# A change to a kernel

A Trainium2 kernel in raw Bass. Each change is traced through the code before it is run; then its result is given, and at the end why.

## The inputs

From the reference program:

~~~python
kernel_name = 'mk_adaln_d2_jaxref_r8_de1c9b'
~~~

The reference program's inputs, by name, type and shape:

~~~text
L0_attn_x: float32 [2, 1024, 256]
L0_attn_w_qkv: float32 [256, 768]
L0_attn_w_out: float32 [256, 256]
L0_ffn_wq_gate: int32 [704, 256]
L0_ffn_s_gate: float32 [704]
L0_ffn_wq_up: int32 [704, 256]
L0_ffn_s_up: float32 [704]
L0_ffn_wq_down: int32 [256, 704]
L0_ffn_s_down: float32 [256]
L0_c: float32 [2, 256]
L0_wmod: float32 [256, 1536]
L1_attn_q_w: float32 [256, 256]
L1_attn_kv_w: float32 [128, 256]
L1_attn_c_w: float32 [256, 256]
L1_ffn_w_gate_up: float32 [2048, 256]
L1_ffn_w_proj: float32 [256, 1024]
L1_c: float32 [2, 256]
L1_wmod: float32 [256, 1536]
~~~

## The kernel

This version passes the check below. Parts that the changes do not touch are left out, as marked.

~~~python
import struct
from contextlib import ExitStack
import concourse.bass as bass
from concourse import mybir
F32 = mybir.dt.float32
BF16 = mybir.dt.bfloat16
I32 = mybir.dt.int32
ACT = mybir.ActivationFunctionType
ALU = mybir.AluOpType
AXIS_X = mybir.AxisListType.X
P = 128
B, T, D = 2, 1024, 256
TOK = B * T
NT = TOK // P
TILE = 512
NTILE = TOK // TILE
KT = TILE // P
CH = D // P
HEADS, DK = 16, 16
KV_HEADS = 4
GROUP = 4
GROUPS = HEADS // GROUP
UNITS = B * GROUPS
QH = T // TILE
# ... lines 25 to 29 left out
TERNARY_GROUP = 64
LN_EPS = 1e-5
RMS_EPS = 2.0 ** -23
PARTS = 3
Q_PART = [0, 0, 0, 1, 1, 2]
K_PART = [0, 1, 2, 0, 1, 0]
TERMS = len(Q_PART)
M_ROW = TERMS * DK
KROWS = M_ROW + PARTS
SLOTS = 3
MASKED = -1e30
SA, CA, GA, SB, CB, GB = range(6)
def bf16_value(x):
    bits = struct.unpack("<I", struct.pack("<f", x))[0]
    bits = (bits + 0x7FFF + ((bits >> 16) & 1)) & 0xFFFF0000
    return struct.unpack("<f", struct.pack("<I", bits))[0]
class Own:
    def __init__(self, eng, sem):
        self.eng, self.sem, self.n = eng, sem, 0
    def step(self, ins):
        self.n += 1
        ins.then_inc(self.sem, 1)
        self.eng.wait_ge(self.sem, self.n)
def exp_steps():
    out, diagonals = [], 0
    for half in range(QH):
        for j in range(KT * (half + 1)):
            on = j >= KT * half
            out.append((half, j, P * max(j - KT * half, 0), on, diagonals))
            diagonals += on
    return out
STEPS = exp_steps()
NSTEP = len(STEPS)
NDIAG = sum(s[3] for s in STEPS)
def max_tasks():
    out = []
    for half in range(QH):
        tasks = []
        for q in range(KT):
            n = min(GROUP, KT // (q + 1))
            tasks += [("tail", half, q, list(range(h, h + n))) for h in range(0, GROUP, n)]
            if half:
                tasks += [("full", half, q, [h]) for h in range(GROUP)]
        out.append(tasks)
    first, second = out
    return first + second[:2] + [("turn", 0)] + second[2:] + [("turn", 1)]
TASKS = max_tasks()
NTASK = len(TASKS)
assert NTASK % 2 == 0
LAST_OF_HALF = [max(i for i, t in enumerate(TASKS) if t[0] != "turn" and t[1] == h) for h in range(QH)]
TURN_OF_HALF = [i for i, t in enumerate(TASKS) if t[0] == "turn"]
def task_schedule():
    width = [TILE - s[2] for s in STEPS]
    done, out = 0, []
    for k in range(NSTEP):
        upto = min(NTASK - 1, -(-NTASK * sum(width[:k + 1]) // sum(width)))
        out.append(list(range(done, upto)))
        done = upto
    out[-1].append(NTASK - 1)
    return out
SCHEDULE = task_schedule()
PV_LAG = 2
RING = 3
assert NSTEP % RING == 0
COPY_AT, TURN_AT = {2: 1, KT + 2: 0}, {4: 1, KT + 4: 0}
LOOPS = (UNITS - 2) // SLOTS
assert LOOPS * SLOTS == UNITS - 2
MC = [5, 6]
NMC = sum(MC)
def adaln_two_layers(nc, x, w_qkv, w_out, gateT, upT, downT, s_gate, s_up, s_down, cT0, wmod0,
                     q_wT, kv_wT, c_wT, guT, projT, cT1, wmod1, rope_cos, rope_sin, out):
    with ExitStack() as ctx:
        nc.disable_value_cache = True
        def sem(name):
            return ctx.enter_context(nc.semaphore(name))
        def sb(name, shape, dt=F32):
            return ctx.enter_context(nc.sbuf_tensor(name, shape, dt))
        def carve(arena, at, shape, dt):
            n = 1
            for s in shape:
# ... lines 110 to 122 left out
        ident = sb("ident", [P, P])
        identb = sb("identb", [P, P], BF16)
        causal = sb("causal", [P, GROUP, P], BF16)
# ... lines 126 to 140 left out
        vbuf = sb("vbuf", [P, 2 * KT, GROUP, 2 * DK])
# ... lines 142 to 144 left out
        accs = sb("accs", [P, QH, TILE])
        mraw = sb("mraw", [P, 2, GROUP, 2 * KT])
        negm = sb("negm", [P, QH, GROUP, KT])
# ... lines 148 to 150 left out
        qs = carve(qs_a, 0, [SLOTS, QH, GROUP, TILE], BF16)
        ks = carve(ks_a, 0, [SLOTS, GROUP, T], BF16)
# ... lines 153 to 183 left out
        ps = ctx.enter_context(nc.psum_tensor("ps", [P, 8, TILE], F32))
        qd = nc.dram_tensor("q_parts", [2, PARTS, D, TOK], BF16, kind="Internal").ap()
        kd = nc.dram_tensor("k_parts", [2, PARTS, D, TOK], BF16, kind="Internal").ap()
# ... lines 187 to 197 left out
        S = []
        for L in range(2):
            names = {}
            for n in ("p_xn p_tr p_hT q_mm q_ev q_free q_hi q_rest q_parts v_mm v_ev qr_sw qr_cos "
                      "ld mr0 mr1 mx_mm mx_red mc sx ex dg pv vb ac tq rcs nq0 nq1 "
                      "o_tr o_hT y_mm y_add f_xn f_tr f_hT hp_hi hp_rest hp_ready gu_mm sil gmul "
                      "g_hi g_rest g_parts sqs ssum d_mm d_add d_t w_conv").split():
                names[n] = sem(f"{n}_{L}")
            names["q_out"] = [sem(f"q_out{u}_{L}") for u in range(4)]
            S.append(names)
        QU = [4, 3]
        def barrier(eng, k):
            eng.drain().then_inc(phase_end, 1)
            eng.wait_ge(phase_end, 5 * (k + 1))
        block = ctx.enter_context(nc.Block())
        @block.sync
        def _(sp):
            def chunks(w):
                return w.rearrange("(k p) n -> p k n", p=P)
# ... lines 217 to 235 left out
            for L in range(2):
# ... lines 237 to 265 left out
                LOADED = TERMS * (QH + 1) * 16
                def rows_out(unit, slot):
                    for half in range(QH):
                        sp.wait_ge(s["mc"], NMC * unit + MC[0] + half * MC[1])
                        for part in range(PARTS):
                            sp.dma_start(qs[M_ROW + part:M_ROW + part + 1, bass.ds(slot, 1), half]
                                         .rearrange("p o h q -> p (o h q)").rearrange("p (a q) -> p a q", q=P),
                                         mpart[:, half, part, :]).then_inc(s[f"mr{half}"], 16)
# ... lines 274 to 304 left out
        def _(pe):
# ... lines 306 to 330 left out
            def turn(s, ph, n, src):
                if ph != "o":
                    pe.wait_ge(s[ph + "_xn"], n + 1)
                if n >= 1:
                    pe.wait_ge(s[ph + "_hT"], CH * n)
                for c in range(CH):
                    for k in range(KT):
                        mm = pe.transpose(ps[:, c, P * k:P * (k + 1)], src(n, k)[:, P * c:P * (c + 1)], ident[:, :])
                mm.then_inc(s[ph + "_tr"], 1)
            def project(L, n):
                s, w = S[L], (w0, w1)[L]
                pe.wait_ge(s["p_hT"], CH * (n + 1))
                for u in range(QU[L]):
# ... lines 344 to 346 left out
                    for k in range(CH):
                        mm = pe.matmul(ps[0:rows, 2 + u, :], w[:, k, P * u:P * u + rows], hT[:, n % 2, k, :],
                                       start=(k == 0), stop=(k == CH - 1))
                    mm.then_inc(s["q_mm"], 1)
                v_at, v_n = (2 * D, D) if L == 0 else (D + KV_HEADS * DK, KV_HEADS * DK)
                for j in range(2):
                    if n >= 1:
                        pe.wait_ge(s["v_ev"], 2 * (n - 1) + j + 1)
                    for t in range(2):
                        for k in range(CH):
                            mm = pe.matmul(ps[:, 6 + j, t * D:t * D + v_n],
                                           hT[:, n % 2, k, P * (2 * j + t):P * (2 * j + t + 1)],
                                           w[:, k, v_at:v_at + v_n], start=(k == 0), stop=(k == CH - 1))
                    mm.then_inc(s["v_mm"], 1)
            def max_task(L, unit, slot, i):
                s, what = S[L], TASKS[i]
                bank = 2 + i % 2
                if not (isinstance(unit, int) and unit == 0 and i < 2):
                    pe.wait_ge(s["mx_red"], NTASK * unit + i - 1)
                if what[0] == "turn":
                    half = what[1]
                    pe.wait_ge(s["mc"], NMC * unit + (1 if half == 0 else MC[0] + 2))
                    mm = pe.transpose(ps[0:GROUP * KT, bank, 0:P],
                                      negm[:, half].rearrange("p h q -> p (h q)"), ident[:, :])
                else:
                    kind, half, q, heads = what
                    n = P * (q + 1) if kind == "tail" else TILE
                    at = half * TILE if kind == "tail" else 0
                    for j, h in enumerate(heads):
                        mm = pe.matmul(ps[:, bank, n * j:n * (j + 1)],
                                       qs[0:M_ROW, slot, half, h, P * q:P * (q + 1)],
                                       ks[0:M_ROW, slot, 0 if L else h, at:at + n],
                                       start=(j == 0), stop=(kind == "full"), skip_group_check=True)
                    if kind == "tail":
                        for j, h in enumerate(heads):
                            mm = pe.matmul(ps[:, bank, n * (j + 1) - P:n * (j + 1)], identb[:, :], causal[:, 0, :],
                                           start=False, stop=True, skip_group_check=True)
                mm.then_inc(s["mx_mm"], 1)
            def scores(L, unit, slot, k, pair):
                s = S[L]
                half, j, off, _, _ = STEPS[k]
                pe.wait_ge(s["ex"], 2 * NSTEP * unit + 2 * k + pair + 1)
                for h in (2 * pair, 2 * pair + 1):
                    mm = pe.matmul(ps[:, 4 + h, 0:TILE - off], ks[0:KROWS, slot, 0 if L else h, P * j:P * (j + 1)],
                                   qs[0:KROWS, slot, half, h, off:TILE], start=True, stop=True)
                mm.then_inc(s["sx"], 1)
            def values(L, unit, k):
                s = S[L]
                half, j, off, diagonal, d = STEPS[k]
                pe.wait_ge(s["ex"], 2 * NSTEP * unit + 2 * k + 2 + 2)
                if diagonal:
                    pe.wait_ge(s["dg"], 2 * NDIAG * unit + 2 * d + 2)
                if j == 0:
                    pe.wait_ge(s[f"nq{half}"], unit + 1)
                if k == 0:
                    pe.wait_ge(s["vb"], 2 * unit + 1)
                if half == 1 and j == KT:
                    pe.wait_ge(s["vb"], 2 * unit + 2)
                for h in range(GROUP):
                    mm = pe.matmul(ps[2 * DK * h:2 * DK * (h + 1), half, off:TILE], vbuf[:, j, 0 if L else h, :],
                                   prob[:, k % RING, h, 0:TILE - off],
                                   start=(j == 0), stop=(j == KT * (half + 1) - 1))
                mm.then_inc(s["pv"], 1)
            def turn_out(L, unit, half):
                s = S[L]
                pe.wait_ge(s["ac"], 2 * unit + half + 1)
                for k in range(KT):
                    mm = pe.transpose(ps[:, half, P * k:P * (k + 1)], accs[:, half, P * k:P * (k + 1)], ident[:, :])
                mm.then_inc(s["tq"], 1)
            def attend(L, unit, slot, first=False, last=False):
                s = S[L]
                if not last:
                    pe.wait_ge(s["ld"], TERMS * (QH + 1) * 16 * (unit + 2))
                for k in range(NSTEP):
                    half, j = STEPS[k][:2]
                    tasks = [] if last else SCHEDULE[k]
                    cut = [(len(tasks) * i + 1) // 3 for i in range(4)]
                    if j == 0:
                        pe.wait_ge(s[f"mr{half}"], PARTS * 16 * (unit + 1))
                    if k in TURN_AT and not (first and TURN_AT[k]):
                        turn_out(L, unit - TURN_AT[k], TURN_AT[k])
                    for part in range(3):
                        if part == 1:
                            if k >= PV_LAG:
                                values(L, unit, k - PV_LAG)
                            elif not first:
                                values(L, unit - 1, NSTEP + k - PV_LAG)
                        else:
                            scores(L, unit, slot, k, part // 2)
                        for i in tasks[cut[part]:cut[part + 1]]:
                            max_task(L, unit + 1, (slot + 1) % SLOTS, i)
                if last:
                    for k in range(NSTEP - PV_LAG, NSTEP):
                        values(L, unit, k)
                    turn_out(L, unit, 1)
            def out_project(L, n):
                s = S[L]
                pe.wait_ge(s["o_hT"], CH * (n + 1))
                for j in range(2):
                    if n >= 1:
                        pe.wait_ge(s["y_add"], 2 * (n - 1) + j + 1)
                    for t in range(2):
                        for k in range(CH):
                            mm = pe.matmul(ps[:, 2 + j, t * D:(t + 1) * D],
                                           hT[:, n % 2, k, P * (2 * j + t):P * (2 * j + t + 1)],
                                           wo[:, L, n // 2, k, :], start=(k == 0), stop=(k == CH - 1))
                    mm.then_inc(s["y_mm"], 1)
            RG = [C0, C1 + 1]
            def gate_up(L, n, c):
# ... lines 456 to 484 left out
            def down(L, n):
# ... lines 486 to 490 left out
                for j in range(2):
                    if n >= 1:
                        pe.wait_ge(s["d_add" if L == 0 else "d_t"], (2 if L == 0 else KT) * (n - 1) + (j + 1 if L == 0 else 2 * j + 2))
                    for t in range(2):
# ... lines 495 to 500 left out
                        else:
                            for c in range(C1):
                                for part in range(PARTS):
                                    mm = pe.matmul(o, gp[:, part, c, tok], wp1[:, c, :],
                                                   start=(c == 0 and part == 0),
                                                   stop=(c == C1 - 1 and part == PARTS - 1))
                    mm.then_inc(s["d_mm"], 1)
            for L in range(2):
                s = S[L]
# ... lines 510 to 514 left out
                barrier(pe, 1 + 4 * L)
                pe.wait_ge(s["ld"], TERMS * (QH + 1) * 16)
                for i in range(NTASK):
                    max_task(L, 0, 0, i)
                attend(L, 0, 0, first=True)
                with pe.Fori(0, LOOPS) as i:
                    for r in range(SLOTS):
# ... lines 522 to 551 left out
        def _(act):
# ... lines 553 to 580 left out
            def pieces(L, n):
# ... lines 582 to 590 left out
                for j in range(2):
                    act.wait_ge(s["v_mm"], 2 * n + j + 1)
                    act.activation(vall[:, KT * n + 2 * j:KT * n + 2 * j + 2, 0:v_n],
                                   ps[:, 6 + j, :].rearrange("p (t d) -> p t d", t=2)[:, :, 0:v_n],
                                   ACT.Copy).then_inc(s["v_ev"], 1)
            def exps(L, unit, first=False):
                s = S[L]
                for k in range(NSTEP):
                    half, j, off, _, _ = STEPS[k]
                    for pair in range(2):
                        act.wait_ge(s["sx"], 2 * NSTEP * unit + 2 * k + pair + 1)
                        if pair == 0:
                            act.wait_ge(s["pv"], NSTEP * unit + k + 1)
                        act.activation(prob[:, k % RING, 2 * pair:2 * pair + 2, 0:TILE - off],
                                       ps[:, 4 + 2 * pair:6 + 2 * pair, 0:TILE - off], ACT.Exp).then_inc(s["ex"], 1)
                    if k in COPY_AT and not (first and COPY_AT[k]):
                        copy_out(s, unit - COPY_AT[k], COPY_AT[k])
            def copy_out(s, unit, half):
                act.wait_ge(s["pv"], NSTEP * unit + (NSTEP if half else KT) + RING)
                act.activation(accs[:, half, :], ps[:, half, :], ACT.Copy).then_inc(s["ac"], 1)
            def silus(L, n):
                s = S[L]
                R = [C0, C1 + 1][L]
                for c in range([C0, C1][L]):
                    i = R * n + c
                    bank = 2 + 2 * (i % 2)
                    m = [C0, C1][L] * n + c
                    act.wait_ge(s["gu_mm"], i + 1)
                    if m >= 2:
                        act.wait_ge(s["gmul"], (i - 1) if c >= 2 or L == 0 else R * (n - 1) + C1 - 1 + c)
                    if L == 0:
                        act.activation(sl[:, m % 2, :], ps[:, bank, :], ACT.Silu,
                                       scale=sgu[:, 0, c:c + 1]).then_inc(s["sil"], 1)
                    else:
                        act.activation(sl[:, m % 2, :], ps[:, bank, :], ACT.Silu).then_inc(s["sil"], 1)
                        if c >= 1:
                            square(L, n, c - 1)
                        if c == 4 and n + 1 < NTILE:
                            features(L, "f", n + 1, 2)
                if L:
                    square(L, n, C1 - 1)
            def square(L, n, c):
                s, m = S[L], C1 * n + c
                act.wait_ge(s["gmul"], (C1 + 1) * n + c + 1)
                if m >= 2:
                    act.wait_ge(s["ssum"], m - 1)
                act.activation(sq[:, m % 2, :], hh[:, m % 2, :], ACT.Square).then_inc(s["sqs"], 1)
# ... lines 638 to 662 left out
        def _(dve):
            own = Own(dve, dve_own)
            def rsqrt(v, y, t):
                own.step(dve.tensor_scalar(y.bitcast(I32), v.bitcast(I32), -0.5, float(0x5F3759DF), ALU.mult, ALU.add))
                for _ in range(3):
                    own.step(dve.tensor_tensor(t, y, y, ALU.mult))
                    own.step(dve.scalar_tensor_tensor(out=t, in0=t, scalar=-0.5, in1=v, op0=ALU.mult, op1=ALU.mult))
                    own.step(dve.scalar_tensor_tensor(out=y, in0=t, scalar=1.5, in1=y, op0=ALU.add, op1=ALU.mult))
            def statistics(n):
                for k in range(KT):
                    ins = dve.bn_stats(st[:, 0, k, :], xres[:, KT * n + k, :])
                own.step(ins)
                for k in range(KT):
                    ins = dve.bn_aggr(mv[:, KT * n + k, :], st[:, 0, k, :])
                own.step(ins)
                r = slice(KT * n, KT * (n + 1))
                own.step(dve.tensor_scalar(rs_t[:, 0, r], mv[:, r, 1], LN_EPS, None, ALU.add))
                rsqrt(rs_t[:, 0, r], rstd[:, r], rs_t[:, 1, r])
            def normalise(s, ph, n):
                if n >= 2:
                    dve.wait_ge(s[ph + "_tr"], n - 1)
                for k in range(KT):
                    t = KT * n + k
                    ins = dve.tensor_scalar(xn[:, n % 2, k, :], xres[:, t, :], mv[:, t, 0:1], rstd[:, t:t + 1],
                                            ALU.subtract, ALU.mult)
                ins.then_inc(s[ph + "_xn"], 1)
# ... lines 689 to 716 left out
            def cast(i):
                if i >= 2:
                    dve.wait_ge(t_sign, i - 1)
                dve.tensor_copy(tern[:, 4 + i % 2, :], raw1[:, i, :]).then_inc(t_cast, 1)
# ... lines 721 to 741 left out
            def split(L, n):
                s = S[L]
                U = QU[L]
                for u in range(U):
                    rows = KV_HEADS * DK if L and u == 2 else P
                    dve.wait_ge(s["q_ev"], U * n + u + 1)
                    if n >= 1:
                        dve.wait_ge(s["q_out"][u], 16 * n)
                    if L:
                        dve.wait_ge(rope_in, 32)
                        tab = slice(TILE * (n % 2), TILE * (n % 2 + 1))
                        x_, sw = qf[0:rows, u, :], swapped[0:rows, 0, :]
                        dve.stream_shuffle(sw, x_, [i ^ 1 for i in range(32)]).then_inc(s["qr_sw"], 1)
                        dve.wait_ge(s["qr_sw"], U * n + u + 1)
                        own.step(dve.tensor_tensor(sw, sw, rope[0:rows, 1, tab], ALU.mult))
                        dve.wait_ge(s["qr_cos"], U * n + u + 1)
                        own.step(dve.tensor_tensor(x_, x_, sw, ALU.add))
                    dve.tensor_copy(qp[0:rows, u, 0, :], qf[0:rows, u, :]).then_inc(s["q_hi"], 1)
                for u in range(U):
                    rows = KV_HEADS * DK if L and u == 2 else P
                    dve.wait_ge(s["q_rest"], U * n + u + 1)
                    own.step(dve.tensor_copy(qp[0:rows, u, 1, :], qf[0:rows, u, :]))
                    dve.tensor_tensor(qp[0:rows, u, 2, :], qf[0:rows, u, :], qp[0:rows, u, 1, :],
                                      ALU.subtract).then_inc(s["q_parts"], 1)
            def max_task(L, unit, i):
                s, what = S[L], TASKS[i]
                bank = 2 + i % 2
                dve.wait_ge(s["mx_mm"], NTASK * unit + i + 1)
                if what[0] == "turn":
                    dve.tensor_copy(mrow[:, what[1], 0, :], ps[0:GROUP * KT, bank, 0:P]).then_inc(s["mx_red"], 1)
                else:
                    kind, half, q, heads = what
                    n = P * (q + 1) if kind == "tail" else TILE
                    dve.tensor_reduce(mraw[:, int(kind == "tail"), heads[0]:heads[-1] + 1, half * KT + q],
                                      ps[:, bank, 0:n * len(heads)].rearrange("p (h k) -> p h k", k=n),
                                      AXIS_X, ALU.max).then_inc(s["mx_red"], 1)
                    if i == LAST_OF_HALF[half]:
                        negate(s, unit, half, i)
                for half in range(QH):
                    turned = TURN_OF_HALF[half]
                    if i in range(turned, turned + 4):
                        row_part(s, unit, half, i - turned)
                    if half == QH - 1 and i == turned:
                        for j in range(1, 4):
                            row_part(s, unit, half, j)
            def negate(s, unit, half, i):
                tail = mraw[:, 1, :, half * KT:(half + 1) * KT]
                dve.wait_ge(s["mx_red"], NTASK * unit + i + 1)
                if half:
                    full = mraw[:, 0, :, half * KT:(half + 1) * KT]
                    dve.tensor_tensor(tail, tail, full, ALU.max).then_inc(s["mc"], 1)
                    dve.wait_ge(s["mc"], NMC * unit + MC[0] + 1)
                dve.tensor_scalar(negm[:, half, :, :], tail, -1.0, None, ALU.mult).then_inc(s["mc"], 1)
            def row_part(s, unit, half, j):
                row, rest = mrow[:, half, 0, :], mrow[:, half, 1, :]
                before = NMC * unit + MC[0] * half + half + 1
                if j == 0:
                    dve.wait_ge(s["mx_red"], NTASK * unit + TURN_OF_HALF[half] + 1)
                    if not (isinstance(unit, int) and unit == 0):
                        dve.wait_ge(s[f"mr{half}"], PARTS * 16 * unit)
                    dve.tensor_copy(mpart[:, half, 0, :], row).then_inc(s["mc"], 1)
                elif j == 1:
                    dve.wait_ge(s["mc"], before + 1)
                    dve.tensor_tensor(rest, row, mpart[:, half, 0, :], ALU.subtract).then_inc(s["mc"], 1)
                elif j == 2:
                    dve.wait_ge(s["mc"], before + 2)
                    dve.tensor_copy(mpart[:, half, 1, :], rest).then_inc(s["mc"], 1)
                else:
                    dve.wait_ge(s["mc"], before + 3)
                    dve.tensor_tensor(mpart[:, half, 2, :], rest, mpart[:, half, 1, :], ALU.subtract).then_inc(s["mc"], 1)
            def divide(L, unit, half):
                s = S[L]
                b, g = unit // GROUPS, unit % GROUPS
                o = ps[:, half, :].rearrange("p (k h e) -> p k h e", k=KT, h=GROUP)
                dve.wait_ge(s["tq"], 2 * unit + half + 1)
                dve.reciprocal(rc[:, half, :, :], o[:, :, :, DK]).then_inc(s["rcs"], 1)
                dve.wait_ge(s["rcs"], 2 * unit + half + 1)
                dve.tensor_tensor(attn[:, bass.ds(b * 2 * KT + half * KT, KT), bass.ds(g * GROUP * DK, GROUP * DK)]
                                  .rearrange("p k (h e) -> p k h e", e=DK),
                                  o[:, :, :, 0:DK],
                                  rc[:, half, :, :].unsqueeze(3).to_broadcast([P, KT, GROUP, DK]),
                                  ALU.mult).then_inc(s[f"nq{half}"], 1)
            def attend(L, unit, first=False, last=False):
                for k in range(NSTEP):
                    tasks = [] if last else SCHEDULE[k]
                    for i in tasks[:1]:
                        max_task(L, unit + 1, i)
                    if k in TURN_AT and not (first and TURN_AT[k]):
                        divide(L, unit - TURN_AT[k], TURN_AT[k])
                    for i in tasks[1:]:
                        max_task(L, unit + 1, i)
            for L in range(2):
                s = S[L]
                normalise(s, "p", 0)
# ... lines 836 to 838 left out
                    split(L, n)
                barrier(dve, 1 + 4 * L)
                for i in range(NTASK):
                    max_task(L, 0, i)
                attend(L, 0, first=True)
                with dve.Fori(1, UNITS - 1) as i:
                    attend(L, i)
                attend(L, UNITS - 1, last=True)
                divide(L, UNITS - 1, 1)
                barrier(dve, 2 + 4 * L)
                for n in range(NTILE):
                    for j in range(2):
# ... lines 851 to 871 left out
                    def add_down(n):
                        for j in range(2):
                            dve.wait_ge(s["d_mm"], 2 * n + j + 1)
                            r = xres[:, KT * n + 2 * j:KT * n + 2 * j + 2, :].rearrange("p t d -> p (t d)")
                            dve.tensor_tensor(r, ps[:, 6 + j, :], r, ALU.add).then_inc(s["d_add"], 1)
                        dve.wait_ge(s["d_add"], 2 * (n + 1))
                        statistics(n)
# ... lines 879 to 892 left out
                else:
                    def hidden_parts(n):
                        dve.wait_ge(s["f_hT"], CH * (n + 1))
                        if n >= 2:
                            dve.wait_ge(s["gu_mm"], (C1 + 1) * (n - 2) + C1)
                        dve.tensor_copy(hp[:, 0, n % 2], hT[:, n % 2]).then_inc(s["hp_hi"], 1)
                        dve.wait_ge(s["hp_rest"], n + 1)
                        own.step(dve.tensor_copy(hp[:, 1, n % 2], hr))
                        dve.tensor_tensor(hp[:, 2, n % 2], hr, hp[:, 1, n % 2], ALU.subtract).then_inc(s["hp_ready"], 1)
                    def low_parts(n, c):
                        m_ = C1 * n + c
                        dve.wait_ge(s["g_rest"], m_ + 1)
                        own.step(dve.tensor_copy(gp[:, 1, c, :], gr[:, m_ % 2, :]))
                        dve.tensor_tensor(gp[:, 2, c, :], gr[:, m_ % 2, :], gp[:, 1, c, :],
                                          ALU.subtract).then_inc(s["g_parts"], 1)
                    hidden_parts(0)
                    for n in range(NTILE):
                        if n + 1 < NTILE:
                            normalise(s, "f", n + 1)
                        for c in range(C1):
# ... lines 913 to 917 left out
                            dve.tensor_tensor(hh[:, m_ % 2, :], ps[:, 3 + 2 * (i % 2), :], sl[:, m_ % 2, :],
                                              ALU.mult).then_inc(s["gmul"], 1)
                            dve.wait_ge(s["gmul"], i + 1)
                            dve.tensor_copy(gp[:, 0, c, :], hh[:, m_ % 2, :]).then_inc(s["g_hi"], 1)
# ... lines 922 to 927 left out
                        dve.tensor_scalar(rms[:, 0, :], ps[:, 2 + 2 * (((C1 + 1) * n + C1) % 2), 0:KT],
                                          1.0 / HID1, RMS_EPS, ALU.mult, ALU.add).then_inc(s["gmul"], 1)
                        dve.wait_ge(s["gmul"], (C1 + 1) * (n + 1))
                        rsqrt(rms[:, 0, :], rms[:, 1, :], rms[:, 2, :])
                        for t in range(KT):
# ... lines 933 to 935 left out
                            dve.scalar_tensor_tensor(out=yt[:, t % 2, :], in0=ps[:, 6 + t // 2, D * (t % 2):D * (t % 2 + 1)],
                                                     scalar=rms[:, 1, t:t + 1], in1=gb[:, 1, n // 2, :],
                                                     op0=ALU.mult, op1=ALU.mult).then_inc(s["d_t"], 1)
                barrier(dve, 4 + 4 * L)
        @block.gpsimd
        def _(pool):
            own = Own(pool, pool_own)
            for L in range(2):
                pool.sem_inc(S[L]["ex"], 2)
                pool.sem_inc(S[L]["pv"], RING)
                pool.sem_inc(S[L]["nq0"], 1)
                pool.sem_inc(S[L]["nq1"], 1)
            for v, x_ in ((ident[:, :], 0.0), (identb[:, :], 0.0), (causal[:, :, :], 0.0), (gones[:, :], 0.0),
                          (ones[:, :], 1.0), (vbuf[:, :, :, :], 1.0)):
                ins = pool.memset(v, x_)
# ... lines 951 to 956 left out
            pool.affine_select(out=causal[:, :, :], in_=causal[:, :, :], compare_op=ALU.is_ge, fill=MASKED, base=0,
                               pattern=[[0, GROUP], [-1, P]], channel_multiplier=1).then_inc(consts, 1)
            pool.wait_ge(w_in, 16 * 9)
            pool.wait_ge(gates_ready, 1)
# ... lines 961 to 965 left out
            barrier(pool, 0)
            def copy_values(L, unit, part):
                b, g = unit // GROUPS, unit % GROUPS
                n = GROUP if L == 0 else 1
                pool.tensor_copy(vbuf[:, KT * part:KT * (part + 1), 0:n, 0:DK],
                                 vall[:, bass.ds(b * 2 * KT + KT * part, KT), bass.ds(g * n * DK, n * DK)]
                                 .rearrange("p k (h e) -> p k h e", e=DK)).then_inc(S[L]["vb"], 1)
            def attend(L, unit, first=False, last=False):
                s = S[L]
                for k in range(NSTEP):
                    if STEPS[k][3]:
                        for pair in range(2):
                            pool.wait_ge(s["ex"], 2 * NSTEP * unit + 2 * k + pair + 1 + 2)
                            pool.sem_inc(tick, 1)
                            v = prob[:, k % RING, 2 * pair:2 * pair + 2, 0:P]
                            pool.affine_select(out=v, in_=v, compare_op=ALU.is_ge, fill=0.0, base=0,
                                               pattern=[[0, 2], [1, P]], channel_multiplier=-1).then_inc(s["dg"], 1)
                    if k == KT - 1 and not first:
                        pool.wait_ge(s["pv"], NSTEP * unit + RING)
                        copy_values(L, unit, 1)
                    if k == NSTEP - PV_LAG and not last:
                        pool.wait_ge(s["pv"], NSTEP * unit + 2 * KT + RING)
                        copy_values(L, unit + 1, 0)
# ... lines 989 to 992 left out
                def part_of_pool(u, ready, n):
                    if U * n + u and (L and u != 1):
                        pool.wait_ge(s[ready], U * n + u)
# ... lines 996 to 1025 left out
                    def rest_of_input(n):
                        pool.wait_ge(s["hp_hi"], n + 1)
                        if n:
                            pool.wait_ge(s["hp_ready"], n)
                        pool.tensor_tensor(hr, hT[:, n % 2], hp[:, 0, n % 2], ALU.subtract).then_inc(s["hp_rest"], 1)
                    def add_out(n):
                        for t in range(KT):
                            pool.wait_ge(s["d_t"], KT * n + t + 1)
                            r = xres[:, KT * n + t, :]
                            pool.tensor_tensor(r, r, yt[:, t % 2, :], ALU.add).then_inc(s["d_add"], 1)
# ... lines 1036 to 1057 left out
_OUT = (B, T, D)
# ... lines 1059 to 1061 left out
    def padded(w):
        return np.concatenate([w, np.zeros((HP0 - HID0, *w.shape[1:]), w.dtype)])
# ... lines 1064 to 1077 left out
def kernel(**inputs):
    import concourse.bacc as _bacc
    from concourse import mybir as _mybir
    from concourse.bass_utils import run_bass_kernel_spmd as _run
    nc = _bacc.Bacc("TRN2", target_bir_lowering=False, num_devices=1)
    arrays = _arrays(inputs)
    args = {k: nc.dram_tensor(f"in_{k}", v.shape, _mybir.dt.from_np(v.dtype), kind="ExternalInput").ap()
            for k, v in arrays.items()}
    out = nc.dram_tensor("out_0", _OUT, F32, kind="ExternalOutput").ap()
    adaln_two_layers(nc, *args.values(), out)
    r = _run(nc, [{f"in_{k}": v for k, v in arrays.items()}], core_ids=[0])
    return r.results[0]["out_0"]
~~~

## The check

Each version is built for the chip and then run in the instruction-level simulator with its race detector on. The run must end, and the outputs must be finite and agree with the reference within bounds. A version can fail by a data race, a semaphore race, a deadlock, NaN or inf, wrong values, a read of memory that it has not written, or a refusal by the build. The simulator fills memory that was never written with NaN and refuses most reads of bytes that still belong to an earlier tile.

## Change 1, to the kernel above

~~~diff
--- before.py
+++ after.py
@@ -75,25 +75,37 @@
     return first + second[:2] + [("turn", 0)] + second[2:] + [("turn", 1)]
 TASKS = max_tasks()
 NTASK = len(TASKS)
-assert NTASK % 2 == 0
 LAST_OF_HALF = [max(i for i, t in enumerate(TASKS) if t[0] != "turn" and t[1] == h) for h in range(QH)]
 TURN_OF_HALF = [i for i, t in enumerate(TASKS) if t[0] == "turn"]
-def task_schedule():
-    width = [TILE - s[2] for s in STEPS]
-    done, out = 0, []
-    for k in range(NSTEP):
-        upto = min(NTASK - 1, -(-NTASK * sum(width[:k + 1]) // sum(width)))
-        out.append(list(range(done, upto)))
-        done = upto
-    out[-1].append(NTASK - 1)
-    return out
-SCHEDULE = task_schedule()
 PV_LAG = 2
 RING = 3
 assert NSTEP % RING == 0
-COPY_AT, TURN_AT = {2: 1, KT + 2: 0}, {4: 1, KT + 4: 0}
+COPY_AT = {PV_LAG - 1: 1, KT + PV_LAG - 1: 0}
+TURN_AT = {PV_LAG + 2: 1, KT + PV_LAG + 2: 0}
 LOOPS = (UNITS - 2) // SLOTS
 assert LOOPS * SLOTS == UNITS - 2
+def bank_uses(first=False, last=False):
+    width = [TILE - s[2] for s in STEPS]
+    done, n, out = 0, 0, []
+    for k in range(NSTEP):
+        upto = min(NTASK - 1, -(-NTASK * sum(width[:k + 1]) // sum(width)))
+        uses = [] if last else list(range(done, upto))
+        done = upto
+        if k in TURN_AT and not (first and TURN_AT[k]):
+            uses.insert(min(1, len(uses)), ("out", TURN_AT[k]))
+        if k == NSTEP - 1 and not last:
+            uses.append(NTASK - 1)
+        out.append(list(enumerate(uses, n)))
+        n += len(uses)
+    return out
+USES = NTASK + QH
+BANKS = 3
+assert USES % BANKS == 0
+def uses_before(unit):
+    return NTASK if isinstance(unit, int) and unit == 0 else unit * USES + NTASK - 1
+def ring_bank(before, n):
+    return 1 + ((before if isinstance(before, int) else NTASK - 1) + n) % BANKS
+assert (NTASK - 1) % BANKS == 0
 MC = [5, 6]
 NMC = sum(MC)
 def adaln_two_layers(nc, x, w_qkv, w_out, gateT, upT, downT, s_gate, s_up, s_down, cT0, wmod0,
@@ -199,7 +211,7 @@
         for L in range(2):
             names = {}
             for n in ("p_xn p_tr p_hT q_mm q_ev q_free q_hi q_rest q_parts v_mm v_ev qr_sw qr_cos "
-                      "ld mr0 mr1 mx_mm mx_red mc sx ex dg pv vb ac tq rcs nq0 nq1 "
+                      "ld mr0 mr1 mx_mm mx_red mc sx ex dg pv vb ac rcs "
                       "o_tr o_hT y_mm y_add f_xn f_tr f_hT hp_hi hp_rest hp_ready gu_mm sil gmul "
                       "g_hi g_rest g_parts sqs ssum d_mm d_add d_t w_conv").split():
                 names[n] = sem(f"{n}_{L}")
@@ -358,30 +370,38 @@
                                            hT[:, n % 2, k, P * (2 * j + t):P * (2 * j + t + 1)],
                                            w[:, k, v_at:v_at + v_n], start=(k == 0), stop=(k == CH - 1))
                     mm.then_inc(s["v_mm"], 1)
-            def max_task(L, unit, slot, i):
-                s, what = S[L], TASKS[i]
-                bank = 2 + i % 2
-                if not (isinstance(unit, int) and unit == 0 and i < 2):
-                    pe.wait_ge(s["mx_red"], NTASK * unit + i - 1)
+            def use_bank(L, unit, slot, before, n, what):
+                s = S[L]
+                bank = ring_bank(before, n)
+                if not (isinstance(before, int) and before + n < BANKS):
+                    pe.wait_ge(s["mx_red"], before + n + 1 - BANKS)
+                if isinstance(what, int):
+                    mm = max_task(L, unit, slot, TASKS[what], bank)
+                else:
+                    half = what[1]
+                    pe.wait_ge(s["ac"], 2 * unit + half + 1)
+                    for k in range(KT):
+                        mm = pe.transpose(ps[:, bank, P * k:P * (k + 1)], accs[:, half, P * k:P * (k + 1)], ident[:, :])
+                mm.then_inc(s["mx_mm"], 1)
+            def max_task(L, unit, slot, what, bank):
+                s = S[L]
                 if what[0] == "turn":
                     half = what[1]
                     pe.wait_ge(s["mc"], NMC * unit + (1 if half == 0 else MC[0] + 2))
-                    mm = pe.transpose(ps[0:GROUP * KT, bank, 0:P],
-                                      negm[:, half].rearrange("p h q -> p (h q)"), ident[:, :])
-                else:
-                    kind, half, q, heads = what
-                    n = P * (q + 1) if kind == "tail" else TILE
-                    at = half * TILE if kind == "tail" else 0
+                    return pe.transpose(ps[0:GROUP * KT, bank, 0:P],
+                                        negm[:, half].rearrange("p h q -> p (h q)"), ident[:, :])
+                kind, half, q, heads = what
+                n = P * (q + 1) if kind == "tail" else TILE
+                at = half * TILE if kind == "tail" else 0
+                for j, h in enumerate(heads):
+                    mm = pe.matmul(ps[:, bank, n * j:n * (j + 1)], qs[0:M_ROW, slot, half, h, P * q:P * (q + 1)],
+                                   ks[0:M_ROW, slot, 0 if L else h, at:at + n],
+                                   start=(j == 0), stop=(kind == "full"), skip_group_check=True)
+                if kind == "tail":
                     for j, h in enumerate(heads):
-                        mm = pe.matmul(ps[:, bank, n * j:n * (j + 1)],
-                                       qs[0:M_ROW, slot, half, h, P * q:P * (q + 1)],
-                                       ks[0:M_ROW, slot, 0 if L else h, at:at + n],
-                                       start=(j == 0), stop=(kind == "full"), skip_group_check=True)
-                    if kind == "tail":
-                        for j, h in enumerate(heads):
-                            mm = pe.matmul(ps[:, bank, n * (j + 1) - P:n * (j + 1)], identb[:, :], causal[:, 0, :],
-                                           start=False, stop=True, skip_group_check=True)
-                mm.then_inc(s["mx_mm"], 1)
+                        mm = pe.matmul(ps[:, bank, n * (j + 1) - P:n * (j + 1)], identb[:, :], causal[:, 0, :],
+                                       start=False, stop=True, skip_group_check=True)
+                return mm
             def scores(L, unit, slot, k, pair):
                 s = S[L]
                 half, j, off, _, _ = STEPS[k]
@@ -396,35 +416,27 @@
                 pe.wait_ge(s["ex"], 2 * NSTEP * unit + 2 * k + 2 + 2)
                 if diagonal:
                     pe.wait_ge(s["dg"], 2 * NDIAG * unit + 2 * d + 2)
-                if j == 0:
-                    pe.wait_ge(s[f"nq{half}"], unit + 1)
+                if j == 0 and not (isinstance(unit, int) and unit == 0 and half == 0):
+                    pe.wait_ge(s["ac"], 2 * unit + half)
                 if k == 0:
                     pe.wait_ge(s["vb"], 2 * unit + 1)
                 if half == 1 and j == KT:
                     pe.wait_ge(s["vb"], 2 * unit + 2)
                 for h in range(GROUP):
-                    mm = pe.matmul(ps[2 * DK * h:2 * DK * (h + 1), half, off:TILE], vbuf[:, j, 0 if L else h, :],
+                    mm = pe.matmul(ps[2 * DK * h:2 * DK * (h + 1), 0, off:TILE], vbuf[:, j, 0 if L else h, :],
                                    prob[:, k % RING, h, 0:TILE - off],
                                    start=(j == 0), stop=(j == KT * (half + 1) - 1))
                 mm.then_inc(s["pv"], 1)
-            def turn_out(L, unit, half):
-                s = S[L]
-                pe.wait_ge(s["ac"], 2 * unit + half + 1)
-                for k in range(KT):
-                    mm = pe.transpose(ps[:, half, P * k:P * (k + 1)], accs[:, half, P * k:P * (k + 1)], ident[:, :])
-                mm.then_inc(s["tq"], 1)
             def attend(L, unit, slot, first=False, last=False):
                 s = S[L]
                 if not last:
                     pe.wait_ge(s["ld"], TERMS * (QH + 1) * 16 * (unit + 2))
-                for k in range(NSTEP):
+                before = uses_before(unit)
+                for k, uses in enumerate(bank_uses(first, last)):
                     half, j = STEPS[k][:2]
-                    tasks = [] if last else SCHEDULE[k]
-                    cut = [(len(tasks) * i + 1) // 3 for i in range(4)]
+                    cut = [(len(uses) * i + 1) // 3 for i in range(4)]
                     if j == 0:
                         pe.wait_ge(s[f"mr{half}"], PARTS * 16 * (unit + 1))
-                    if k in TURN_AT and not (first and TURN_AT[k]):
-                        turn_out(L, unit - TURN_AT[k], TURN_AT[k])
                     for part in range(3):
                         if part == 1:
                             if k >= PV_LAG:
@@ -433,12 +445,15 @@
                                 values(L, unit - 1, NSTEP + k - PV_LAG)
                         else:
                             scores(L, unit, slot, k, part // 2)
-                        for i in tasks[cut[part]:cut[part + 1]]:
-                            max_task(L, unit + 1, (slot + 1) % SLOTS, i)
+                        for n, what in uses[cut[part]:cut[part + 1]]:
+                            if isinstance(what, int):
+                                use_bank(L, unit + 1, (slot + 1) % SLOTS, before, n, what)
+                            else:
+                                use_bank(L, unit - what[1], slot, before, n, what)
                 if last:
                     for k in range(NSTEP - PV_LAG, NSTEP):
                         values(L, unit, k)
-                    turn_out(L, unit, 1)
+                    use_bank(L, unit, slot, before, QH, ("out", 1))
             def out_project(L, n):
                 s = S[L]
                 pe.wait_ge(s["o_hT"], CH * (n + 1))
@@ -515,7 +530,7 @@
                 barrier(pe, 1 + 4 * L)
                 pe.wait_ge(s["ld"], TERMS * (QH + 1) * 16)
                 for i in range(NTASK):
-                    max_task(L, 0, 0, i)
+                    use_bank(L, 0, 0, 0, i, i)
                 attend(L, 0, 0, first=True)
                 with pe.Fori(0, LOOPS) as i:
                     for r in range(SLOTS):
@@ -607,7 +622,7 @@
                         copy_out(s, unit - COPY_AT[k], COPY_AT[k])
             def copy_out(s, unit, half):
                 act.wait_ge(s["pv"], NSTEP * unit + (NSTEP if half else KT) + RING)
-                act.activation(accs[:, half, :], ps[:, half, :], ACT.Copy).then_inc(s["ac"], 1)
+                act.activation(accs[:, half, :], ps[:, 0, :], ACT.Copy).then_inc(s["ac"], 1)
             def silus(L, n):
                 s = S[L]
                 R = [C0, C1 + 1][L]
@@ -763,30 +778,32 @@
                     own.step(dve.tensor_copy(qp[0:rows, u, 1, :], qf[0:rows, u, :]))
                     dve.tensor_tensor(qp[0:rows, u, 2, :], qf[0:rows, u, :], qp[0:rows, u, 1, :],
                                       ALU.subtract).then_inc(s["q_parts"], 1)
-            def max_task(L, unit, i):
+            def max_task(L, unit, before, n, i):
                 s, what = S[L], TASKS[i]
-                bank = 2 + i % 2
-                dve.wait_ge(s["mx_mm"], NTASK * unit + i + 1)
+                bank = ring_bank(before, n)
+                dve.wait_ge(s["mx_mm"], before + n + 1)
                 if what[0] == "turn":
                     dve.tensor_copy(mrow[:, what[1], 0, :], ps[0:GROUP * KT, bank, 0:P]).then_inc(s["mx_red"], 1)
                 else:
                     kind, half, q, heads = what
-                    n = P * (q + 1) if kind == "tail" else TILE
+                    m = P * (q + 1) if kind == "tail" else TILE
                     dve.tensor_reduce(mraw[:, int(kind == "tail"), heads[0]:heads[-1] + 1, half * KT + q],
-                                      ps[:, bank, 0:n * len(heads)].rearrange("p (h k) -> p h k", k=n),
+                                      ps[:, bank, 0:m * len(heads)].rearrange("p (h k) -> p h k", k=m),
                                       AXIS_X, ALU.max).then_inc(s["mx_red"], 1)
                     if i == LAST_OF_HALF[half]:
-                        negate(s, unit, half, i)
+                        negate(s, unit, half, before + n + 1)
                 for half in range(QH):
                     turned = TURN_OF_HALF[half]
                     if i in range(turned, turned + 4):
+                        if i == turned:
+                            dve.wait_ge(s["mx_red"], before + n + 1)
                         row_part(s, unit, half, i - turned)
                     if half == QH - 1 and i == turned:
                         for j in range(1, 4):
                             row_part(s, unit, half, j)
-            def negate(s, unit, half, i):
+            def negate(s, unit, half, reduced):
                 tail = mraw[:, 1, :, half * KT:(half + 1) * KT]
-                dve.wait_ge(s["mx_red"], NTASK * unit + i + 1)
+                dve.wait_ge(s["mx_red"], reduced)
                 if half:
                     full = mraw[:, 0, :, half * KT:(half + 1) * KT]
                     dve.tensor_tensor(tail, tail, full, ALU.max).then_inc(s["mc"], 1)
@@ -796,7 +813,6 @@
                 row, rest = mrow[:, half, 0, :], mrow[:, half, 1, :]
                 before = NMC * unit + MC[0] * half + half + 1
                 if j == 0:
-                    dve.wait_ge(s["mx_red"], NTASK * unit + TURN_OF_HALF[half] + 1)
                     if not (isinstance(unit, int) and unit == 0):
                         dve.wait_ge(s[f"mr{half}"], PARTS * 16 * unit)
                     dve.tensor_copy(mpart[:, half, 0, :], row).then_inc(s["mc"], 1)
@@ -809,27 +825,28 @@
                 else:
                     dve.wait_ge(s["mc"], before + 3)
                     dve.tensor_tensor(mpart[:, half, 2, :], rest, mpart[:, half, 1, :], ALU.subtract).then_inc(s["mc"], 1)
-            def divide(L, unit, half):
+            def divide(L, unit, half, before, n):
                 s = S[L]
                 b, g = unit // GROUPS, unit % GROUPS
-                o = ps[:, half, :].rearrange("p (k h e) -> p k h e", k=KT, h=GROUP)
-                dve.wait_ge(s["tq"], 2 * unit + half + 1)
+                o = ps[:, ring_bank(before, n), :].rearrange("p (k h e) -> p k h e", k=KT, h=GROUP)
+                dve.wait_ge(s["mx_mm"], before + n + 1)
                 dve.reciprocal(rc[:, half, :, :], o[:, :, :, DK]).then_inc(s["rcs"], 1)
                 dve.wait_ge(s["rcs"], 2 * unit + half + 1)
                 dve.tensor_tensor(attn[:, bass.ds(b * 2 * KT + half * KT, KT), bass.ds(g * GROUP * DK, GROUP * DK)]
                                   .rearrange("p k (h e) -> p k h e", e=DK),
                                   o[:, :, :, 0:DK],
                                   rc[:, half, :, :].unsqueeze(3).to_broadcast([P, KT, GROUP, DK]),
-                                  ALU.mult).then_inc(s[f"nq{half}"], 1)
+                                  ALU.mult).then_inc(s["mx_red"], 1)
             def attend(L, unit, first=False, last=False):
-                for k in range(NSTEP):
-                    tasks = [] if last else SCHEDULE[k]
-                    for i in tasks[:1]:
-                        max_task(L, unit + 1, i)
-                    if k in TURN_AT and not (first and TURN_AT[k]):
-                        divide(L, unit - TURN_AT[k], TURN_AT[k])
-                    for i in tasks[1:]:
-                        max_task(L, unit + 1, i)
+                before = uses_before(unit)
+                for k, uses in enumerate(bank_uses(first, last)):
+                    for n, what in uses:
+                        if isinstance(what, int):
+                            max_task(L, unit + 1, before, n, what)
+                        else:
+                            divide(L, unit - what[1], what[1], before, n)
+                if last:
+                    divide(L, unit, 1, before, QH)
             for L in range(2):
                 s = S[L]
                 normalise(s, "p", 0)
@@ -839,12 +856,11 @@
                     split(L, n)
                 barrier(dve, 1 + 4 * L)
                 for i in range(NTASK):
-                    max_task(L, 0, i)
+                    max_task(L, 0, 0, i, i)
                 attend(L, 0, first=True)
                 with dve.Fori(1, UNITS - 1) as i:
                     attend(L, i)
                 attend(L, UNITS - 1, last=True)
-                divide(L, UNITS - 1, 1)
                 barrier(dve, 2 + 4 * L)
                 for n in range(NTILE):
                     for j in range(2):
@@ -943,8 +959,6 @@
             for L in range(2):
                 pool.sem_inc(S[L]["ex"], 2)
                 pool.sem_inc(S[L]["pv"], RING)
-                pool.sem_inc(S[L]["nq0"], 1)
-                pool.sem_inc(S[L]["nq1"], 1)
             for v, x_ in ((ident[:, :], 0.0), (identb[:, :], 0.0), (causal[:, :, :], 0.0), (gones[:, :], 0.0),
                           (ones[:, :], 1.0), (vbuf[:, :, :, :], 1.0)):
                 ins = pool.memset(v, x_)
~~~

### Trace

1. Hunks in order.
- Module level: `SCHEDULE` goes; `COPY_AT` becomes {1: 1, 5: 0}; `TURN_AT` is rewritten as {4: 1, 8: 0}; `bank_uses`, `USES`, `BANKS`, `uses_before` and `ring_bank` are new.
- Semaphores: `tq`, `nq0` and `nq1` go.
- PE: `use_bank` runs max tasks and output transposes through PSUM banks 1 to 3, counted on `mx_red`/`mx_mm`; `values` accumulates both halves in bank 0 and waits on `ac`; `turn_out` goes; the prologue uses `use_bank`.
- ACT: `copy_out` reads bank 0.
- DVE: `max_task`, `negate`, `row_part`, `divide` and `attend` follow the new counts; `divide` increments `mx_red`.
- Pool: the two `nq` seeds go.

2. The constants by hand. Half 0 has 1+2+4+4 = 11 tails; half 1 has 11 tails and 16 fulls; with two turns `NTASK` = 40. Turn 0 is task 13 and turn 1 is task 39; `LAST_OF_HALF` is [10, 38]. `USES` = 42. Both 42 and 39 divide by 3, so the assertions hold. Widths sum to 4608, and `upto` runs 5, 8, 10, 12, 16, 20, 25, 29, 34, 37, 39, 39; task 39 is appended at k = 11. Every task appears once.

3. Do the use counts run on across units? The prologue makes 40 uses, so `before` is 40 for unit 0. `first` skips ("out", 1), leaving 41 uses, total 81. `uses_before(1)` = 42 + 39 = 81. Each middle unit adds 42: unit 2 starts at 123 = 84 + 39. Unit 7 starts at 333; its uses are out 1 (index 0), out 0 (index 1) and the final out 1 at `QH` = 2. PE and DVE read the same list, and PE's `cut` slices are consecutive from 0 to `len(uses)`. The counts agree.

4. Do the banks agree? With a register in `before`, `ring_bank` uses 39 + n, so 1 + n % 3; the true `unit * 42 + 39` is also 0 mod 3. For unit 0, 40 + n follows the prologue's last use, 39. Global use g takes bank 1 + g % 3 everywhere, including 333 for unit 7.

5. Reuse of a ring bank: `pe.wait_ge(s["mx_red"], before + n + 1 - BANKS)` is g − 2, so uses 0 to g − 3 are finished, and g − 3 is the last owner of that bank. Uses 0, 1, 2 skip the wait after `barrier(pe, 1 + 4 * L)`. DVE gives one `mx_red` per use: the copy, the reduce, or the final multiply of `divide`. The reciprocal's read of PSUM is complete before that multiply because of `dve.wait_ge(s["rcs"], ...)`. DVE reads after `mx_mm >= before + n + 1`. So no engine reaches a ring bank while another has it.

6. Bank 0 across halves. `values` with j = 0 waits for `ac >= 2 * unit + half`. `ac` rises in the order (0,0), (0,1), (1,0), and so on. For unit 3, half 0 the value is 6, all copies of units 0 to 2; half 1 needs 7, the copy (3,0). Unit 0 half 0 skips, with no earlier copy after the barrier. `copy_out` waits for `12u + 4 + 3` or `12u + 12 + 3`, exactly the values of its half plus the seed. Each start matmul has off = 0, and each h writes its own 32-partition quadrant. The Trainium skill's PSUM page limits the clearing by a first matmul to the bank's written quadrants, so the four heads do not clear one another's bits.

7. Could the earlier copy and the later wait lock PE and ACT? In unit u at k = 1, PE issues scores pair 0, `values(u-1, 11)`, scores pair 1. ACT finishes both exps of k = 1, then copies (u−1, 1), whose `pv` need is that value step. At k = 2 PE issues scores pair 0, then waits in `values(u, 0)` for `ac` = 2u; PE is already past what the copy needs, and ACT's next exps, those of k = 2, come after the copy. Likewise `values(u, 3)` at k = 5, copy (u, 0) after exps k = 5, `values(u, 4)` at k = 6. With the old k = 2 and 6 the copy would have stood behind a score not yet issued; the new indices avoid that. No cycle here.

8. Output transposes: out 1 at k = 4 needs `ac >= 2u`, already passed at k = 2; out 0 at k = 8 needs `2u + 1`, passed at k = 6. On the last unit the final out 1 needs 16 and comes after all values. The call of the final `copy_out` lies in omitted lines; the old `turn_out` needed the same count.

9. The waits removed with `nq` and `tq`. The old `nq` protected the bank that held the transpose result; that result now lies in the ring and step 5 covers it. It also ordered ACT's rewrite of `accs` after PE's transposes. Copy (u, 1) waits for `pv` from `values(u, 11)`, behind the transposes of (u−1, 1) at k = 4. In the last unit no `mx_red` wait covers index 0 before that, so PE order alone must serve. The Trainium skill's tensor-engine page says matmuls start and finish in program order, and a transpose is a matmul. That closes it. In middle units the later ring waits add a semaphore chain as well.

10. `rc` in the last unit: index 0 uses `rc[1]`, index 2 rewrites it, and PE's wait for index 2 is only `before`. DVE, a strict FIFO in the skill, waits on the `rcs` of index 1's reciprocal, issued after index 0's multiply, before it goes on to index 2. The rewrite follows the read. `rcs` counts 2 * unit + half + 1 in order (0,0), (0,1), and so on, unchanged.

11. `mc` and `mrow`. Negate of half 0 is the first `mc` in a unit; turn 0 waits for 1. Then four row parts at tasks 13 to 16, two in the second negate at task 38: 7 = `MC[0] + 2`, turn 1's wait. The moved wait at `if i == turned` is `before + n + 1`, after the copy into `mrow` and before `row_part` j = 0. `negate` gets the same count for its last reduce. Divides between tasks do not touch `mc`. In `max_task` the width is renamed `m`, so the parameter `n` keeps the use index in the later waits.

12. PE runs ahead while DVE waits for `mr`: that DMA needs `mc` of the previous unit, finished by task 39 of that unit. The omitted `load` could wait on a renamed count; the printed lines do not show it. The diff touches no such line.

13. PSUM groups: turn 0 in the prologue (g = 13, bank 2) now follows task 10, whose columns 0 to 383 never had a stop. Would a transpose there be refused? Those matmuls carry `skip_group_check=True`, and DVE already read such columns in the passing code. Transposes start afresh and nothing accumulates onto them. The Trainium skill does not say what a group check does here.

14. Operand legality: an output transpose fills 4 × 128 fp32 columns, exactly one bank. `divide` has one PSUM tensor input, `o`, and `rc` in SBUF. No new allocation exists. Names `tq`, `nq0`, `nq1`, `SCHEDULE` and `turn_out` do not occur in any other printed line.

15. Weighing: no fault was found. The riskiest new access is the shared accumulation bank 0, closed by `pe.wait_ge(s["ac"], 2 * unit + half)` together with the earlier `COPY_AT`. Remaining doubt lies in omitted lines and in group checks on reused ring banks. The forecast is a pass.

Verdict before the run: it passes the check (chance of passing: 86 in 100).

### Result

The version passed the check.

## Why change 1 passed

A near version deadlocked:

~~~text
DeadlockException: Deadlock detected!
simulate(): machine quiescent with 8 timeline(s) still parked — deadlock:
  Core 0: PE waits for ACT, ACT waits for PE.
  The program has branches, so an instruction said to be still to come may never run.
  Core 0: PE is stuck at I-5732 (EventSemaphore, just before kernel.py:427): ex_0 (Sem146) is 193 and must be >= 194. ACT I-11088 (Activation, kernel.py:620) adds 1 on each pass of its loop, and ACT is stuck in that loop at I-11295; 23 more instructions would add to it.
[cut]
~~~

From that version to this one:

~~~diff
--- before.py
+++ after.py
@@ -83,5 +83,4 @@
 COPY_AT = {PV_LAG - 1: 1, KT + PV_LAG - 1: 0}
 TURN_AT = {PV_LAG + 2: 1, KT + PV_LAG + 2: 0}
-TURN_LAST = max(TURN_AT)
 LOOPS = (UNITS - 2) // SLOTS
 assert LOOPS * SLOTS == UNITS - 2
@@ -95,6 +94,6 @@
         if k in TURN_AT and not (first and TURN_AT[k]):
             uses.insert(min(1, len(uses)), ("out", TURN_AT[k]))
-        if k == NSTEP - 1:
-            uses += [("out", 1)] if last else [NTASK - 1]
+        if k == NSTEP - 1 and not last:
+            uses.append(NTASK - 1)
         out.append(list(enumerate(uses, n)))
         n += len(uses)
@@ -450,10 +449,10 @@
                             if isinstance(what, int):
                                 use_bank(L, unit + 1, (slot + 1) % SLOTS, before, n, what)
-                            elif k > TURN_LAST:
-                                for i in range(NSTEP - PV_LAG, NSTEP):
-                                    values(L, unit, i)
-                                use_bank(L, unit, slot, before, n, what)
                             else:
                                 use_bank(L, unit - what[1], slot, before, n, what)
+                if last:
+                    for k in range(NSTEP - PV_LAG, NSTEP):
+                        values(L, unit, k)
+                    use_bank(L, unit, slot, before, QH, ("out", 1))
             def out_project(L, n):
                 s = S[L]
@@ -846,5 +845,7 @@
                             max_task(L, unit + 1, before, n, what)
                         else:
-                            divide(L, unit if k > TURN_LAST else unit - what[1], what[1], before, n)
+                            divide(L, unit - what[1], what[1], before, n)
+                if last:
+                    divide(L, unit, 1, before, QH)
             for L in range(2):
                 s = S[L]
~~~

The passing version holds at its tightest point, the tail of the last unit. Its final output transpose needs `values(7, 11)`, and that step waits for `ex >= 2 * NSTEP * unit + 2 * k + 2 + 2` = 168 + 22 + 4 = 194, the 192 exps of units 0 to 7 plus the seed of 2. The last exp needs `scores(L, unit, slot, 11, 1)`. The new `if last:` block stands after the whole k loop, so those scores are issued before the wait.

The near version put `("out", 1)` into the list of k = 11. A list of one gives cuts 0, 0, 1, 1, so the use ran in part 1, between scores pair 0 and pair 1. Its branch `k > TURN_LAST` (11 > 8) issued `values` for 10 and 11 there. `ex` could reach only 2 + 168 + 23 = 193. The message shows exactly this: `ex_0` "is 193 and must be >= 194", with PE waiting for ACT and ACT for PE.

The rule comes from the code: PE's instructions are issued in one program, and a wait stops every later one, here the scores that the wait needs. `COPY_AT` at 1 and 5 keeps the same rule for bank 0, because each copy, and the exps ahead of it on ACT, need only PE instructions issued before the `values` that waits on `ac`.

The trace in hindsight. The forecast was right. Step 7 decided it: it applied the rule behind the near deadlock, a PE wait standing ahead of the scores that ACT needs, to the copies. Step 8 met the tail only with "comes after all values" and did not check that these values come after the last scores pair; step 3 placed the use correctly at `QH`, index 2. Step 8 left the last `copy_out` call to omitted lines, and steps 12 and 13 left open the omitted `load` and the group check. The pass settles these three for the build and the simulator; a run on a chip was not run.

To carry over. When work is moved into an interleaved PE schedule, compute the slot in which each added wait falls, and check that every PE instruction its count depends on is issued before it, above all in the last iteration, where the pipeline drains.
